# Cross-attention block followed by a routed mixture-of-experts layer with residuals

A Trainium2 kernel in raw Bass, and a series of changes to it. Each change is traced through the code, then its result is given.

The kernel runs four batches of 512 tokens through cross-attention and then a two-of-E expert layer with one shared unit. A Python list `PLAN` fixes the order of steps, and the tensor, scalar, vector and Pool engines each walk that list and act on the kinds that concern them, while the sync engine issues most loads and the stores. Matrix products go to eight PSUM banks: six rotate among the uses recorded in `uses`, and `po` and `pd` hold the attention sums, with `pd` also holding the expert sum. Every transfer of data is ordered by a semaphore: `bank_ready` tells that a bank is filled, `released` names the count that frees it, and named semaphores cover the SBUF buffers. Inside VectorE, `chain` makes an instruction wait for the one before it.

## The inputs

The reference program's inputs, by name, type and shape:

~~~text
x: float32 [4, 512, 128]
ctx_768: float32 [4, 77, 96]
L0_xattn_wq: float32 [128, 128]
L0_xattn_bq: float32 [128]
L0_xattn_wk: float32 [96, 128]
L0_xattn_bk: float32 [128]
L0_xattn_wv: float32 [96, 128]
L0_xattn_bv: float32 [128]
L0_xattn_wo: float32 [128, 128]
L0_xattn_bo: float32 [128]
L0_ffn_router_w: float32 [16, 128]
L0_ffn_router_bias: float32 [16]
L0_ffn_up_proj: float32 [16, 128, 64]
L0_ffn_gate_proj: float32 [16, 128, 64]
L0_ffn_down_proj: float32 [16, 64, 128]
L0_ffn_sh_gate: float32 [128, 128]
L0_ffn_sh_up: float32 [128, 128]
L0_ffn_sh_down: float32 [128, 128]
~~~

## The kernel

This version passes the check below.

~~~python
from contextlib import ExitStack
import concourse.bass as bass
from concourse import mybir
F32 = mybir.dt.float32
F32R = mybir.dt.float32r
U32 = mybir.dt.uint32
ALU = mybir.AluOpType
ACT = mybir.ActivationFunctionType
AX = mybir.AxisListType
P = 128
QUAD = 32
EPS = 1e-5
def build(nc, x, ctx_t, wq, bq, wk, wv, wo, bo, router_t, router_bias, up, gate, down,
          sh_gate_t, sh_up_t, sh_down_t, consts, v_mask_c, out):
    B, S, D = x.shape
    H, HD = 16, D // 16
    G, HG = 4, 4
    SK = ctx_t.shape[2]
    C1 = ctx_t.shape[0]
    GK = HG * SK
    KC = [(0, 104), (104, 206), (206, 308)]
    NJ = len(KC)
    T = S // P
    E, _, F = up.shape
    NP = E // 2
    NU = NP + 1
    SCALE = float(HD) ** -0.5
    assert D == P and GK == KC[-1][1] and 2 * F == P and HG * HD == QUAD
    ctx = ExitStack()
    with ctx:
        def sb(name, shape, dt=F32):
            return ctx.enter_context(nc.sbuf_tensor(name, shape, dt))
        def sem(name):
            return ctx.enter_context(nc.semaphore(name))
        x_sb = sb("x_sb", [P, B, T, D])
        x_bo = sb("x_bo", [P, B, T, D])
        x2 = sb("x2", [P, B, T, D])
        ctx_sb = sb("ctx_sb", [C1, B, SK])
        ctx_rep = sb("ctx_rep", [C1, B, HG, SK])
        cst = sb("cst", [P, consts.shape[1]])
        ident = cst[:, 0:P]
        k_mask = cst[:, P:P + G * HG].rearrange("p (g h) -> p g h", g=G)
        pair_rows = cst[:, P + G * HG:P + G * HG + E]
        iota = cst[:, P + G * HG + E:P + G * HG + 2 * E]
        v_mask = sb("v_mask", [P, NJ, D])
        wq_sb = sb("wq_sb", [P, G, P])
        wq_hi = sb("wq_hi", [P, G, P], F32R)
        wq_lo = sb("wq_lo", [P, G, P], F32R)
        bq_sb = sb("bq_sb", [P, G])
        wk_sb = sb("wk_sb", [C1, G, P])
        wv_sb = sb("wv_sb", [C1, D])
        wo_sb = sb("wo_sb", [P, D])
        bo_sb = sb("bo_sb", [P, D])
        rw_sb = sb("rw_sb", [P, E])
        rw_st = sb("rw_st", [P, 2, E], F32R)
        rb_sb = sb("rb_sb", [P, E])
        wg_sb = sb("wg_sb", [P, NU, P])
        wu_sb = sb("wu_sb", [P, NU, P])
        wg_hi = sb("wg_hi", [P, NU, P], F32R)
        wg_lo = sb("wg_lo", [P, NU, P], F32R)
        wu_hi = sb("wu_hi", [P, NU, P], F32R)
        wu_lo = sb("wu_lo", [P, NU, P], F32R)
        wd_sb = sb("wd_sb", [P, NU, D])
        sel = sb("sel", [P, E, F], F32R)
        k_st = sb("k_st", [P, G, B * SK], F32R)
        k_bd = sb("k_bd", [P, G, B, GK], F32R)
        v_bd = sb("v_bd", [P, B, NJ, D])
        stats = sb("stats", [P, 2, T, 6])
        mean_var = sb("mean_var", [P, 2, T, 2])
        var_eps = sb("var_eps", [P, 2, T])
        rstd = sb("rstd", [P, 2, T])
        minus_half = sb("minus_half", [P, T])
        xn = sb("xn", [P, 2, T, D])
        xt_hi = sb("xt_hi", [P, S], F32R)
        xt_lo = sb("xt_lo", [P, S], F32R)
        q_st = sb("q_st", [P, 2, G, S], F32R)
        neg_max = sb("neg_max", [P, T, H])
        max_st = sb("max_st", [P, T, P], F32R)
        probs = sb("probs", [P, 8, S])
        den_sb = sb("den_sb", [P, S])
        den_inv = sb("den_inv", [P, T, H])
        den_rep = sb("den_rep", [P, T, D])
        inv_t = sb("inv_t", [P, S])
        att_t = sb("att_t", [P, S])
        x2t_hi = sb("x2t_hi", [P, B * S], F32R)
        x2t_lo = sb("x2t_lo", [P, B * S], F32R)
        logits = sb("logits", [P, T, E])
        top_v = sb("top_v", [P, T, 8])
        top_i = sb("top_i", [P, T, 8], U32)
        top_f = sb("top_f", [P, T, 2])
        gap = sb("gap", [P, T])
        gap_exp = sb("gap_exp", [P, T])
        gap_sum = sb("gap_sum", [P, T])
        top_w = sb("top_w", [P, T, 2])
        picked = sb("picked", [P, T, 2, E])
        combine = sb("combine", [P, T, E])
        comb_st = sb("comb_st", [P, T, P], F32R)
        comb_t = sb("comb_t", [P, B * S], F32R)
        silu = sb("silu", [P, 2, S])
        hid_u = sb("hid_u", [P, 2, S])
        hid = sb("hid", [P, 3, S])
        y_sb = sb("y_sb", [P, 2, T, D])
        banks = [ctx.enter_context(nc.psum_tensor(f"bank{i}", [P, 512], F32)) for i in range(8)]
        po, pd = banks[6], banks[7]
        acc = pd
        names = ("consts", "v_mask", "ctx", "wk", "wv", "wq", "bq", "wo", "bo", "rw", "rb", "wgu", "wd")
        ld = {n: sem(f"ld_{n}") for n in names}
        ld_x = [sem(f"ld_x{b}") for b in range(B)]
        bank_ready = [sem(f"bank{k}_ready") for k in range(6)]
        dve_step = sem("dve_step")
        var_ready = [sem("var1_ready"), sem("var2_ready")]
        rstd_ready = [sem("rstd1_ready"), sem("rstd2_ready")]
        picked_ready = sem("picked_ready")
        zeroed = sem("zeroed")
        ctx_rep_ready = sem("ctx_rep_ready")
        wq_split = sem("wq_split")
        rw_split = sem("rw_split")
        k_hi_ready = sem("k_hi_ready")
        k_st_ready = sem("k_st_ready")
        k_bd_ready = sem("k_bd_ready")
        v_bd_ready = sem("v_bd_ready")
        stats_ready = [sem("stats1_ready"), sem("stats2_ready")]
        xn_ready = [sem("xn1_ready"), sem("xn2_ready")]
        x_bo_ready = sem("x_bo_ready")
        xt_hi_ready = sem("xt_hi_ready")
        xt_lo_ready = sem("xt_lo_ready")
        q_hi_ready = sem("q_hi_ready")
        q_lo_ready = sem("q_lo_ready")
        max_done = sem("max_done")
        max_st_ready = sem("max_st_ready")
        q_max_ready = sem("q_max_ready")
        exp_done = sem("exp_done")
        pv_done = sem("pv_done")
        den_copied = sem("den_copied")
        den_inv_ready = sem("den_inv_ready")
        den_rep_ready = sem("den_rep_ready")
        inv_t_ready = sem("inv_t_ready")
        att_ready = sem("att_ready")
        x2_ready = sem("x2_ready")
        x2t_hi_ready = sem("x2t_hi_ready")
        x2t_lo_ready = sem("x2t_lo_ready")
        router_read = sem("router_read")
        gap_ready = sem("gap_ready")
        gap_exp_ready = sem("gap_exp_ready")
        comb_st_ready = sem("comb_st_ready")
        comb_t_ready = sem("comb_t_ready")
        w_hi_ready = sem("w_hi_ready")
        w_lo_ready = sem("w_lo_ready")
        sel_ready = sem("sel_ready")
        silu_done = sem("silu_done")
        hid_u_done = sem("hid_u_done")
        hid_ready = sem("hid_ready")
        down_done = sem("down_done")
        y_ready = sem("y_ready")
        out_done = [sem("out_done_even"), sem("out_done_odd")]
        def projections(b):
            return [("norm", b, 0), ("xt", b, 0)] + [("q", b, g) for g in range(G)]
        def maxima(b):
            return [("sq", b, m) for m in range(T * G)]
        def place_maxima(b):
            return [("place_max", b, 0), ("max", b, 0)]
        def attention(b):
            steps = []
            for m in range(NJ * G):
                steps.append(("st", b, m))
                if m in (6, 10):
                    steps.append(("weigh", b, (m - 6) // G))
            return steps + [("weigh", b, NJ - 1), ("den_copy", b, 0)]
        def output(b):
            return [("den", b, 0), ("inv", b, 0), ("wo", b, 0), ("norm2", b, 0), ("x2t", b, 0), ("router", b, 0),
                    ("route", b, 0)]
        def combination(b):
            return [("gap_exp", b, 0), ("combine", b, 0), ("comb", b, 0)]
        def experts(n):
            steps = [("unit", n, 0)]
            for p in range(1, NU):
                steps += [("unit", n, p), ("down", n, p - 1)]
            return steps + [("down", n, NU - 1)]
        def weave(*tracks):
            placed = [(a + (z - a) * k / len(steps), n, step)
                      for n, (a, z, steps) in enumerate(tracks) for k, step in enumerate(steps)]
            return [step for _, _, step in sorted(placed, key=lambda x: x[:2])]
        PLAN = projections(0)[:1] + weave((0, 1, [("k", g, 0) for g in range(G)]), (.6, 1.3, projections(0)[1:2] + [("moments", 1, 0), ("k_bd", 0, 0)] + projections(0)[2:]))
        PLAN += weave((0, 1, maxima(0)), (0.0, 0.4, [("ctx_rep", b, 0) for b in range(B)]), (.3, .4, [("k_bd", 1, 0)]), (0, 1.2, projections(1)))
        PLAN += weave((0, 0.9, [("v", b, 0) for b in range(B)]), (0, 0.5, place_maxima(0)), (0, 0, maxima(1)[:4]))
        PLAN += weave((0, 1, attention(0)), (0, 0.95, maxima(1)[4:]), (.2, 0.2, [("moments", 2, 0), ("x_bo", 0, 0)]), (.2, .95, [("sel", 0, 0), ("k_bd", 2, 0), ("x_bo", 1, 0)]),
                      (.4, 1.0, [("split_gate", 0, 0), ("split_router", 0, 0), ("split_up", 0, 0)]))
        PLAN += place_maxima(1)[:1]
        PLAN += weave((.1, 1, attention(1)), (0, 1.1, output(0)), (0, 0.05, place_maxima(1)[1:]),
                      (0., .65, projections(2)), (.85, 1.3, combination(0)), (1., 1.3, experts(0)[:1]))
        PLAN += weave((0, 1, experts(0)[1:]), (0, .6, maxima(2)), (.7, .95, place_maxima(2)), (.05, 1.15, output(1)), (.75, 0.8, [("moments", 3, 0), ("k_bd", 3, 0), ("x_bo", 2, 0)]))
        PLAN += weave((0, 1, attention(2)), (0, .1, [("store", 0, 0)]), (0, 1.3, projections(3)), (0., .6, combination(1)))
        PLAN += weave((0, 1, experts(1)), (0, .6, maxima(3)), (.6, .85, place_maxima(3)), (.35, 1.15, output(2)), (.75, 0.8, [("x_bo", 3, 0)]))
        PLAN += weave((0, 1, attention(3)), (0, .1, [("store", 1, 0)]), (0., .7, combination(2)))
        PLAN += weave((0, 1, experts(2)), (0., .7, output(3)), (.7, 1.3, combination(3)), (.9, 1.3, experts(3)[:1]))
        PLAN += [("store", 2, 0)] + experts(3)[1:] + [("store", 3, 0)]
        SINGLE = ("k", "v", "xt", "q", "max", "den", "inv", "wo", "x2t", "router", "comb", "sq", "st")
        uses, bank_of, count_of, before = [], {}, {}, {}
        last_on = [None] * 6
        filled = [0] * 6
        for kind, b, g in PLAN:
            for use in ([("gate", b, g), ("up", b, g), ("spread", b, g)][:3 if g > 0 else 2] if kind == "unit" else
                        [(kind, b, g)] if kind in SINGLE else []):
                k = len(uses) % 6
                before[use] = last_on[k]
                last_on[k] = use
                filled[k] += 1
                bank_of[use], count_of[use] = k, filled[k]
                uses.append(use)
        def bank(*use):
            return banks[bank_of[use]]
        def filled_by(*use):
            return bank_ready[bank_of[use]], count_of[use]
        def released(kind, b, g):
            if kind == "up":
                return (hid_u_done, b * NP + g) if g > 0 else (hid_ready, b * NU + 1)
            return {"k": (k_st_ready, b + 1), "v": (v_bd_ready, b + 1), "comb": (comb_t_ready, b + 1),
                    "den": (den_inv_ready, b + 1), "xt": (xt_lo_ready, b + 1), "q": (q_lo_ready, b * G + g + 1),
                    "inv": (inv_t_ready, b + 1), "wo": (x2_ready, b + 1), "x2t": (x2t_lo_ready, b + 1),
                    "max": (q_max_ready, (b + 1) * G), "router": (router_read, b + 1),
                    "sq": (max_done, b * T * G + g + 1), "st": (exp_done, b * NJ * G + g + 1),
                    "gate": (silu_done, b * NU + g + 1), "spread": (hid_ready, b * NU + g + 1)}[kind]
        weighed_before = {n: sum(1 for s in PLAN[:PLAN.index(("down", n, 0))] if s[0] == "den_copy")
                          for n in range(B)}
        stored_before = {b: sum(1 for s in PLAN[:PLAN.index(("weigh", b, 0))] if s[0] == "store")
                         for b in range(B)}
        def quads(g):
            return [a for a in range(4) if a != g]
        block = ctx.enter_context(nc.Block())
        @block.sync
        def _(sp):
            sp.dma_start(ctx_sb[:], ctx_t).then_inc(ld["ctx"], 16)
            sp.dma_start(wk_sb[:], wk).then_inc(ld["wk"], 16)
            sp.dma_start(cst[:], consts).then_inc(ld["consts"], 16)
            sp.dma_start(bq_sb[:], bq).then_inc(ld["bq"], 16)
            sp.dma_start(wv_sb[:], wv).then_inc(ld["wv"], 16)
            sp.dma_start(v_mask[:], v_mask_c).then_inc(ld["v_mask"], 16)
            for b in range(1, B):
                sp.dma_start(x_sb[:, b], x[b].rearrange("(t p) d -> p t d", p=P)).then_inc(ld_x[b], 16)
            sp.dma_start(bo_sb[:], bo.partition_broadcast(P)).then_inc(ld["bo"], 16)
            sp.dma_start(wo_sb[:], wo).then_inc(ld["wo"], 16)
            sp.dma_start(rw_sb[:], router_t).then_inc(ld["rw"], 16)
            sp.dma_start(rb_sb[:], router_bias.partition_broadcast(P)).then_inc(ld["rb"], 16)
            sp.dma_start(wg_sb[:, 1:NU, :].rearrange("p n (a f) -> p (n a) f", a=2),
                         gate.rearrange("e d f -> d e f")).then_inc(ld["wgu"], 16)
            sp.dma_start(wg_sb[:, 0, :], sh_gate_t).then_inc(ld["wgu"], 16)
            sp.dma_start(wu_sb[:, 1:NU, :].rearrange("p n (a f) -> p (n a) f", a=2),
                         up.rearrange("e d f -> d e f")).then_inc(ld["wgu"], 16)
            sp.dma_start(wu_sb[:, 0, :], sh_up_t).then_inc(ld["wgu"], 16)
            sp.dma_start(wd_sb[:, 1:NU, :], down.rearrange("(n a) f d -> (a f) n d", a=2)).then_inc(ld["wd"], 16)
            sp.dma_start(wd_sb[:, 0, :], sh_down_t).then_inc(ld["wd"], 16)
            for n in range(B):
                sp.wait_ge(y_ready, n + 1)
                sp.dma_start(out[n].rearrange("(t p) d -> p t d", p=P), y_sb[:, n % 2])\
                    .then_inc(out_done[n % 2], 16)
            sp.wait_ge(out_done[0], 16 * (B // 2))
            sp.wait_ge(out_done[1], 16 * (B // 2))
        @block.gpsimd
        def _(pool):
            def inverse_root(which, n):
                pool.wait_ge(stats_ready[which], n + 1)
                nc.gpsimd.tensor_scalar(var_eps[:, which], mean_var[:, which, :, 1], EPS, None, ALU.add)\
                    .then_inc(var_ready[which], 1)
                pool.wait_ge(var_ready[which], n + 1)
                nc.gpsimd.tensor_tensor(rstd[:, which], var_eps[:, which], minus_half[:], ALU.pow)\
                    .then_inc(rstd_ready[which], 1)
            def expand_k(b):
                for g in range(G):
                    if b == 0:
                        pool.wait_ge(k_st_ready, g + 1)
                    keys = k_st[:, g, b * SK:(b + 1) * SK].bitcast(F32)
                    nc.gpsimd.tensor_tensor(
                        k_bd[:, g, b].rearrange("p (h k) -> p h k", h=HG),
                        keys.unsqueeze(1).to_broadcast([P, HG, SK]),
                        k_mask[:, g].unsqueeze(2).to_broadcast([P, HG, SK]), ALU.mult).then_inc(k_bd_ready, 1)
            def add_bo(b):
                pool.wait_ge(ld_x[b], 16)
                nc.gpsimd.tensor_tensor(x_bo[:, b], x_sb[:, b], bo_sb[:].unsqueeze(1).to_broadcast([P, T, D]),
                                        ALU.add).then_inc(x_bo_ready, 1)
            nc.gpsimd.memset(minus_half[:], -0.5).then_inc(zeroed, 1)
            nc.gpsimd.memset(max_st[:].bitcast(F32), 0.0).then_inc(zeroed, 1)
            nc.gpsimd.memset(comb_st[:].bitcast(F32), 0.0).then_inc(zeroed, 1)
            pool.wait_ge(zeroed, 3)
            inverse_root(0, 0)
            for kind, b, g in PLAN:
                if kind == "moments":
                    inverse_root(0, b)
                elif kind == "wo":
                    inverse_root(1, b)
                elif kind == "k_bd":
                    if b == 0:
                        pool.wait_ge(ld["consts"], 16)
                    expand_k(b)
                elif kind == "x_bo":
                    if b == 0:
                        pool.wait_ge(ld["bo"], 16)
                    add_bo(b)
                elif kind == "sel":
                    nc.gpsimd.tensor_copy(sel[:], pair_rows.unsqueeze(2).to_broadcast([P, E, F]))\
                        .then_inc(sel_ready, 1)
                elif kind == "split_gate":
                    pool.wait_ge(w_hi_ready, 1)
                    nc.gpsimd.tensor_tensor(wg_lo[:], wg_sb[:], wg_hi[:].bitcast(F32), ALU.subtract)\
                        .then_inc(w_lo_ready, 1)
                elif kind == "split_up":
                    pool.wait_ge(w_hi_ready, 2)
                    nc.gpsimd.tensor_tensor(wu_lo[:], wu_sb[:], wu_hi[:].bitcast(F32), ALU.subtract)\
                        .then_inc(w_lo_ready, 1)
        @block.scalar
        def _(act):
            def copy_bank(dst, *use, done):
                act.wait_ge(*filled_by(*use))
                nc.scalar.activation(dst, bank(*use)[:, 0:dst.shape[-1]], ACT.Copy).then_inc(done, 1)
            act.dma_start(x_sb[:, 0], x[0].rearrange("(t p) d -> p t d", p=P)).then_inc(ld_x[0], 16)
            act.dma_start(wq_sb[:], wq).then_inc(ld["wq"], 16)
            for kind, b, g in PLAN:
                if kind == "k":
                    copy_bank(k_st[:, b], "k", b, 0, done=k_hi_ready)
                elif kind == "xt":
                    copy_bank(xt_hi[:], "xt", b, 0, done=xt_hi_ready)
                elif kind == "q":
                    act.wait_ge(*filled_by("q", b, g))
                    if b == 0:
                        act.wait_ge(ld["bq"], 16)
                    nc.scalar.activation(q_st[:, b % 2, g], bank("q", b, g)[:, 0:S], ACT.Identity,
                                         bias=bq_sb[:, g:g + 1]).then_inc(q_hi_ready, 1)
                elif kind == "ctx_rep":
                    nc.scalar.activation(ctx_rep[:, b], ctx_sb[:, b].unsqueeze(1).to_broadcast([C1, HG, SK]),
                                         ACT.Copy).then_inc(ctx_rep_ready, 1)
                elif kind == "max":
                    act.wait_ge(*filled_by("max", b, 0))
                    for g in range(G):
                        a = slice(QUAD * g, QUAD * (g + 1))
                        nc.scalar.activation(q_st[a, b % 2, g], bank("max", b, 0)[a, 0:S], ACT.Copy)\
                            .then_inc(q_max_ready, 1)
                elif kind == "st":
                    e = b * NJ * G + g
                    rows = KC[g // G][1] - KC[g // G][0]
                    act.wait_ge(*filled_by("st", b, g))
                    if e >= 8:
                        act.wait_ge(pv_done, (e - 8) // G + 1)
                    nc.scalar.activation(probs[0:rows, e % 8], bank("st", b, g)[0:rows, :], ACT.Exp,
                                         scale=SCALE).then_inc(exp_done, 1)
                elif kind == "den_copy":
                    act.wait_ge(pv_done, NJ * (b + 1))
                    if b > 0:
                        act.wait_ge(*filled_by("den", b - 1, 0))
                    nc.scalar.activation(den_sb[:], pd[:], ACT.Copy).then_inc(den_copied, 1)
                elif kind == "inv":
                    copy_bank(inv_t[:], "inv", b, 0, done=inv_t_ready)
                elif kind == "x2t":
                    copy_bank(x2t_hi[:, b * S:(b + 1) * S], "x2t", b, 0, done=x2t_hi_ready)
                elif kind == "gap_exp":
                    act.wait_ge(gap_ready, b + 1)
                    nc.scalar.activation(gap_exp[:], gap[:], ACT.Exp).then_inc(gap_exp_ready, 1)
                elif kind == "comb":
                    copy_bank(comb_t[:, b * S:(b + 1) * S], "comb", b, 0, done=comb_t_ready)
                elif kind == "split_gate":
                    act.wait_ge(ld["wgu"], 64)
                    nc.scalar.activation(wg_hi[:], wg_sb[:], ACT.Copy).then_inc(w_hi_ready, 1)
                elif kind == "split_up":
                    nc.scalar.activation(wu_hi[:], wu_sb[:], ACT.Copy).then_inc(w_hi_ready, 1)
                elif kind == "unit":
                    u = b * NU + g
                    act.wait_ge(*filled_by("gate", b, g))
                    if u >= 2:
                        act.wait_ge(*released("up", *divmod(u - 2, NU)))
                    nc.scalar.activation(silu[:, u % 2], bank("gate", b, g)[:], ACT.Silu).then_inc(silu_done, 1)
        @block.vector
        def _(dve):
            steps = [0]
            def chain(ins):
                ins.then_inc(dve_step, 1)
                steps[0] += 1
                dve.wait_ge(dve_step, steps[0])
            def moments(which, n, src):
                for t in range(T):
                    ins = nc.vector.bn_stats(stats[:, which, t], src[:, n, t])
                chain(ins)
                for t in range(T):
                    ins = nc.vector.bn_aggr(mean_var[:, which, t], stats[:, which, t])
                ins.then_inc(stats_ready[which], 1)
            def normalise(which, n, src):
                dve.wait_ge(rstd_ready[which], n + 1)
                if n > 0:
                    dve.wait_ge(*filled_by(("xt", "x2t")[which], n - 1, 0))
                for t in range(T):
                    ins = nc.vector.tensor_scalar(xn[:, which, t], src[:, n, t], mean_var[:, which, t, 0:1],
                                                  rstd[:, which, t:t + 1], ALU.subtract, ALU.mult)
                ins.then_inc(xn_ready[which], 1)
            def low_part(dst, hi, *use, hi_ready, done):
                dve.wait_ge(hi_ready, use[1] + 1)
                nc.vector.tensor_tensor(dst, bank(*use)[:, 0:S], hi.bitcast(F32), ALU.subtract).then_inc(done, 1)
            def expert(n, p):
                u = n * NU + p
                dve.wait_ge(silu_done, u + 1)
                dve.wait_ge(*filled_by("up", n, p))
                if u >= 3:
                    dve.wait_ge(down_done, u - 2)
                if p > 0:
                    nc.vector.tensor_tensor(hid_u[:, u % 2], bank("up", n, p)[:], silu[:, u % 2], ALU.mult)\
                        .then_inc(hid_u_done, 1)
                    dve.wait_ge(hid_u_done, n * NP + p)
                    dve.wait_ge(*filled_by("spread", n, p))
                    nc.vector.tensor_tensor(hid[:, u % 3], bank("spread", n, p)[:], hid_u[:, u % 2], ALU.mult)\
                        .then_inc(hid_ready, 1)
                else:
                    nc.vector.tensor_tensor(hid[:, u % 3], bank("up", n, p)[:], silu[:, u % 2], ALU.mult)\
                        .then_inc(hid_ready, 1)
            def route(b):
                dve.wait_ge(*filled_by("router", b, 0))
                if b == 0:
                    dve.wait_ge(ld["rb"], 16)
                parts = bank("router", b, 0)[:, 0:T * 2 * E].rearrange("p (t a e) -> p t a e", a=2, e=E)
                chain(nc.vector.tensor_tensor(logits[:], parts[:, :, 0], rb_sb[:].unsqueeze(1)
                                              .to_broadcast([P, T, E]), ALU.add))
                nc.vector.tensor_tensor(logits[:], parts[:, :, 1], logits[:], ALU.add).then_inc(router_read, 1)
                dve.wait_ge(router_read, b + 1)
                for t in range(T):
                    ins = nc.vector.max(top_v[:, t], logits[:, t])
                chain(ins)
                nc.vector.tensor_tensor(gap[:], top_v[:, :, 1], top_v[:, :, 0], ALU.subtract)\
                    .then_inc(gap_ready, 1)
                for t in range(T):
                    ins = nc.vector.max_index(top_i[:, t], top_v[:, t], logits[:, t])
                chain(ins)
                chain(nc.vector.tensor_copy(top_f[:], top_i[:, :, 0:2]))
                nc.vector.tensor_tensor(
                    picked[:], iota.unsqueeze(1).to_broadcast([P, 2 * T, E])
                    .rearrange("p (t a) e -> p t a e", a=2),
                    top_f[:].unsqueeze(3).to_broadcast([P, T, 2, E]), ALU.is_equal).then_inc(picked_ready, 1)
            def combine_weights(b):
                dve.wait_ge(gap_exp_ready, b + 1)
                chain(nc.vector.tensor_scalar(gap_sum[:], gap_exp[:], 1.0, None, ALU.add))
                chain(nc.vector.reciprocal(top_w[:, :, 0], gap_sum[:]))
                chain(nc.vector.tensor_tensor(top_w[:, :, 1], gap_exp[:], top_w[:, :, 0], ALU.mult))
                dve.wait_ge(picked_ready, b + 1)
                chain(nc.vector.tensor_tensor(picked[:], picked[:],
                                              top_w[:].unsqueeze(3).to_broadcast([P, T, 2, E]), ALU.mult))
                chain(nc.vector.tensor_tensor(combine[:], picked[:, :, 0], picked[:, :, 1], ALU.add))
                chain(nc.vector.tensor_copy(comb_st[:, :, 0:E], combine[:]))
                nc.vector.tensor_tensor(comb_st[:, :, QUAD:QUAD + E], combine[:],
                                        comb_st[:, :, 0:E].bitcast(F32), ALU.subtract).then_inc(comb_st_ready, 1)
            def row_maximum(b, m):
                t, g = m // G, m % G
                if b > 0 and m == 0:
                    dve.wait_ge(max_st_ready, b)
                dve.wait_ge(*filled_by("sq", b, m))
                nc.vector.tensor_reduce(neg_max[:, t, g * HG:(g + 1) * HG],
                                        bank("sq", b, m)[:, 0:GK].rearrange("p (h k) -> p h k", h=HG),
                                        AX.X, ALU.max, negate=True).then_inc(max_done, 1)
            def place_maximum(b):
                dve.wait_ge(max_done, (b + 1) * T * G)
                if b > 0:
                    dve.wait_ge(*filled_by("max", b - 1, 0))
                heads = neg_max[:].rearrange("p t (g h) -> p t g h", g=G)
                placed = max_st[:].rearrange("p t (g c) -> p t g c", g=G)
                chain(nc.vector.tensor_copy(placed[:, :, :, 0:HG], heads))
                nc.vector.tensor_tensor(placed[:, :, :, HG:2 * HG], heads, placed[:, :, :, 0:HG].bitcast(F32),
                                        ALU.subtract).then_inc(max_st_ready, 1)
            def store(n):
                dve.wait_ge(down_done, (n + 1) * NU)
                if n >= 2:
                    dve.wait_ge(out_done[n % 2], 16 * (n // 2))
                nc.vector.tensor_tensor(y_sb[:, n % 2].rearrange("p t d -> p (t d)"), acc[:],
                                        x2[:, n].rearrange("p t d -> p (t d)"), ALU.add).then_inc(y_ready, 1)
            dve.wait_ge(ld_x[0], 16)
            moments(0, 0, x_sb)
            dve.wait_ge(ld["wq"], 16)
            chain(nc.vector.tensor_copy(wq_hi[:], wq_sb[:]))
            nc.vector.tensor_tensor(wq_lo[:], wq_sb[:], wq_hi[:].bitcast(F32), ALU.subtract).then_inc(wq_split, 1)
            dve.wait_ge(zeroed, 3)
            for kind, b, g in PLAN:
                if kind == "k":
                    a = slice(QUAD * quads(b)[2], QUAD * quads(b)[2] + QUAD)
                    dve.wait_ge(k_hi_ready, b + 1)
                    nc.vector.tensor_tensor(k_st[a, b], bank("k", b, 0)[a, 0:B * SK], k_st[a, b].bitcast(F32),
                                            ALU.subtract).then_inc(k_st_ready, 1)
                elif kind == "v":
                    if b == 0:
                        dve.wait_ge(ld["v_mask"], 16)
                    dve.wait_ge(*filled_by("v", b, 0))
                    for j, (a, z) in enumerate(KC):
                        ins = nc.vector.tensor_tensor(v_bd[0:z - a, b, j], v_mask[0:z - a, j],
                                                      bank("v", b, 0)[0:z - a, j * D:(j + 1) * D], ALU.mult)
                    ins.then_inc(v_bd_ready, 1)
                elif kind == "moments":
                    dve.wait_ge(ld_x[b], 16)
                    moments(0, b, x_sb)
                elif kind == "norm":
                    normalise(0, b, x_sb)
                elif kind == "xt":
                    low_part(xt_lo[:], xt_hi[:], "xt", b, 0, hi_ready=xt_hi_ready, done=xt_lo_ready)
                elif kind == "q":
                    a = slice(QUAD * quads(g)[1], QUAD * quads(g)[1] + QUAD)
                    dve.wait_ge(q_hi_ready, b * G + g + 1)
                    nc.vector.scalar_tensor_tensor(
                        out=q_st[a, b % 2, g], in0=bank("q", b, g)[a, 0:S], scalar=bq_sb[a, g:g + 1],
                        in1=q_st[a, b % 2, g].bitcast(F32), op0=ALU.add, op1=ALU.subtract).then_inc(q_lo_ready, 1)
                elif kind == "sq":
                    row_maximum(b, g)
                elif kind == "place_max":
                    place_maximum(b)
                elif kind == "den":
                    dve.wait_ge(*filled_by("den", b, 0))
                    nc.vector.reciprocal(den_inv[:].rearrange("p t h -> p (t h)"),
                                         bank("den", b, 0)[:].rearrange("p (n d) -> p n d", d=HD)[:, :, 0])\
                        .then_inc(den_inv_ready, 1)
                    dve.wait_ge(den_inv_ready, b + 1)
                    nc.vector.tensor_copy(den_rep[:].rearrange("p t (h d) -> p (t h) d", d=HD),
                                          den_inv[:].rearrange("p t h -> p (t h)").unsqueeze(2)
                                          .to_broadcast([P, T * H, HD])).then_inc(den_rep_ready, 1)
                elif kind == "inv":
                    dve.wait_ge(inv_t_ready, b + 1)
                    nc.vector.tensor_tensor(att_t[:], po[:], inv_t[:], ALU.mult).then_inc(att_ready, 1)
                elif kind == "wo":
                    dve.wait_ge(*filled_by("wo", b, 0))
                    dve.wait_ge(x_bo_ready, b + 1)
                    nc.vector.tensor_tensor(x2[:, b].rearrange("p t d -> p (t d)"), bank("wo", b, 0)[:],
                                            x_bo[:, b].rearrange("p t d -> p (t d)"), ALU.add)\
                        .then_inc(x2_ready, 1)
                    dve.wait_ge(x2_ready, b + 1)
                    moments(1, b, x2)
                elif kind == "norm2":
                    normalise(1, b, x2)
                elif kind == "x2t":
                    low_part(x2t_lo[:, b * S:(b + 1) * S], x2t_hi[:, b * S:(b + 1) * S], "x2t", b, 0,
                             hi_ready=x2t_hi_ready, done=x2t_lo_ready)
                elif kind == "split_router":
                    dve.wait_ge(ld["rw"], 16)
                    chain(nc.vector.tensor_copy(rw_st[:, 0], rw_sb[:]))
                    nc.vector.tensor_tensor(rw_st[:, 1], rw_sb[:], rw_st[:, 0].bitcast(F32), ALU.subtract)\
                        .then_inc(rw_split, 1)
                elif kind == "route":
                    route(b)
                elif kind == "combine":
                    combine_weights(b)
                elif kind == "unit":
                    expert(b, g)
                elif kind == "store":
                    store(b)
        @block.tensor
        def _(pe):
            def take(*use):
                if before[use]:
                    pe.wait_ge(*released(*before[use]))
                return banks[bank_of[use]], bank_ready[bank_of[use]]
            def transposes(src, *use):
                ps, ready = take(*use)
                for t in range(T):
                    ins = nc.tensor.transpose(ps[:, t * P:(t + 1) * P], src(t), ident)
                ins.then_inc(ready, 1)
            def gate_up(n, p):
                tok = slice(n * S, (n + 1) * S)
                for kind, hi, lo in (("gate", wg_hi, wg_lo), ("up", wu_hi, wu_lo)):
                    ps, ready = take(kind, n, p)
                    nc.tensor.matmul(ps[:], hi[:, p], x2t_hi[:, tok], start=True, stop=False)
                    nc.tensor.matmul(ps[:], hi[:, p], x2t_lo[:, tok], start=False, stop=False)
                    nc.tensor.matmul(ps[:], lo[:, p], x2t_hi[:, tok], start=False, stop=True).then_inc(ready, 1)
                if p > 0:
                    ps, ready = take("spread", n, p)
                    if p == 1:
                        pe.wait_ge(comb_t_ready, n + 1)
                    nc.tensor.matmul(ps[:], sel[:, 2 * p - 2:2 * p].rearrange("p e f -> p (e f)"),
                                     comb_t[:, tok], start=True, stop=True).then_inc(ready, 1)
            def down_proj(n, p):
                u = n * NU + p
                if p == 0:
                    pe.wait_ge(den_copied, weighed_before[n])
                    if n > 0:
                        pe.wait_ge(y_ready, n)
                pe.wait_ge(hid_ready, u + 1)
                for t in range(T):
                    ins = nc.tensor.matmul(acc[:, t * D:(t + 1) * D], hid[:, u % 3, t * P:(t + 1) * P],
                                           wd_sb[:, p], start=(p == 0 and t == 0), stop=(p == NU - 1),
                                           skip_group_check=True)
                ins.then_inc(down_done, 1)
            pe.wait_ge(ld["ctx"], 16)
            pe.wait_ge(ld["wk"], 16)
            for kind, b, g in PLAN:
                if kind == "k":
                    ps, ready = take("k", b, 0)
                    nc.tensor.matmul(ps[:, 0:B * SK], wk_sb[:, b], ctx_sb[:].rearrange("c b k -> c (b k)"),
                                     start=True, stop=True).then_inc(ready, 1)
                elif kind == "xt":
                    if b == 0:
                        pe.wait_ge(ld["consts"], 16)
                    pe.wait_ge(xn_ready[0], b + 1)
                    transposes(lambda t: xn[:, 0, t], "xt", b, 0)
                elif kind == "v":
                    ps, ready = take("v", b, 0)
                    pe.wait_ge(ctx_rep_ready, b + 1)
                    if b == 0:
                        pe.wait_ge(ld["wv"], 16)
                    for j, (a, z) in enumerate(KC):
                        ins = nc.tensor.matmul(ps[0:z - a, j * D:(j + 1) * D],
                                               ctx_rep[:, b].rearrange("c h k -> c (h k)")[:, a:z], wv_sb[:],
                                               start=True, stop=True)
                    ins.then_inc(ready, 1)
                elif kind == "q":
                    ps, ready = take("q", b, g)
                    if b == 0 and g == 0:
                        pe.wait_ge(wq_split, 1)
                    pe.wait_ge(xt_hi_ready, b + 1)
                    nc.tensor.matmul(ps[:, 0:S], wq_hi[:, g], xt_hi[:], start=True, stop=False)
                    nc.tensor.matmul(ps[:, 0:S], wq_lo[:, g], xt_hi[:], start=False, stop=False)
                    pe.wait_ge(xt_lo_ready, b + 1)
                    nc.tensor.matmul(ps[:, 0:S], wq_hi[:, g], xt_lo[:], start=False, stop=True).then_inc(ready, 1)
                elif kind == "sq":
                    t, gr = g // G, g % G
                    ps, ready = take("sq", b, g)
                    if t == 0:
                        pe.wait_ge(q_lo_ready, b * G + gr + 1)
                        pe.wait_ge(k_bd_ready, b * G + gr + 1)
                    nc.tensor.matmul(ps[:, 0:GK], q_st[:, b % 2, gr, t * P:(t + 1) * P], k_bd[:, gr, b],
                                     start=True, stop=True).then_inc(ready, 1)
                elif kind == "max":
                    pe.wait_ge(max_st_ready, b + 1)
                    transposes(lambda t: max_st[:, t].bitcast(F32), "max", b, 0)
                elif kind == "st":
                    j, gr = g // G, g % G
                    a, z = KC[j]
                    ps, ready = take("st", b, g)
                    if j == 0:
                        pe.wait_ge(q_max_ready, b * G + gr + 1)
                    nc.tensor.matmul(ps[0:z - a, :], k_bd[:, gr, b, a:z], q_st[:, b % 2, gr],
                                     start=True, stop=True).then_inc(ready, 1)
                elif kind == "weigh":
                    a, z = KC[g]
                    if g == 0:
                        pe.wait_ge(v_bd_ready, b + 1)
                        if b > 0:
                            pe.wait_ge(den_copied, b)
                            pe.wait_ge(att_ready, b)
                        if stored_before[b]:
                            pe.wait_ge(y_ready, stored_before[b])
                    for out_ps, lhs in ((po, v_bd[0:z - a, b, g]), (pd, v_mask[0:z - a, g])):
                        for gr in range(G):
                            e = b * NJ * G + g * G + gr
                            pe.wait_ge(exp_done, e + 1)
                            q = slice(QUAD * gr, QUAD * (gr + 1))
                            ins = nc.tensor.matmul(out_ps[q, :], lhs[:, q], probs[0:z - a, e % 8],
                                                   start=(g == 0), stop=(g == NJ - 1))
                    ins.then_inc(pv_done, 1)
                elif kind == "den":
                    pe.wait_ge(den_copied, b + 1)
                    transposes(lambda t: den_sb[:, t * P:(t + 1) * P], "den", b, 0)
                elif kind == "inv":
                    pe.wait_ge(den_rep_ready, b + 1)
                    transposes(lambda t: den_rep[:, t], "inv", b, 0)
                elif kind == "wo":
                    ps, ready = take("wo", b, 0)
                    if b == 0:
                        pe.wait_ge(ld["wo"], 16)
                    pe.wait_ge(att_ready, b + 1)
                    for t in range(T):
                        ins = nc.tensor.matmul(ps[:, t * D:(t + 1) * D], att_t[:, t * P:(t + 1) * P], wo_sb[:],
                                               start=True, stop=True)
                    ins.then_inc(ready, 1)
                elif kind == "x2t":
                    pe.wait_ge(xn_ready[1], b + 1)
                    transposes(lambda t: xn[:, 1, t], "x2t", b, 0)
                elif kind == "router":
                    ps, ready = take("router", b, 0)
                    if b == 0:
                        pe.wait_ge(rw_split, 1)
                    pe.wait_ge(x2t_hi_ready, b + 1)
                    pe.wait_ge(x2t_lo_ready, b + 1)
                    for t in range(T):
                        tok = slice(b * S + t * P, b * S + (t + 1) * P)
                        nc.tensor.matmul(ps[:, t * 2 * E:t * 2 * E + E], x2t_lo[:, tok], rw_st[:, 0],
                                         start=True, stop=False, skip_group_check=True)
                        ins = nc.tensor.matmul(ps[:, t * 2 * E:(t + 1) * 2 * E], x2t_hi[:, tok],
                                               rw_st[:].rearrange("p a e -> p (a e)"), start=False, stop=True,
                                               skip_group_check=True)
                    ins.then_inc(ready, 1)
                elif kind == "comb":
                    pe.wait_ge(comb_st_ready, b + 1)
                    transposes(lambda t: comb_st[:, t].bitcast(F32), "comb", b, 0)
                elif kind == "unit":
                    if b == 0 and g == 0:
                        pe.wait_ge(w_lo_ready, 2)
                        pe.wait_ge(sel_ready, 1)
                        pe.wait_ge(ld["wd"], 32)
                    gate_up(b, g)
                elif kind == "down":
                    down_proj(b, g)
_ARGS = ["x", "ctx_t", "wq", "bq", "wk", "wv", "wo", "bo", "router_t", "router_bias", "up", "gate", "down",
         "sh_gate_t", "sh_up_t", "sh_down_t", "consts", "v_mask"]
def kernel(**inputs):
    import numpy as np
    from concourse import bacc
    from concourse.bass_utils import run_bass_kernel_spmd
    a = {n.replace("L0_xattn_", "").replace("L0_ffn_", ""): np.asarray(v) for n, v in inputs.items()}
    x, y = a["x"], a["ctx_768"]
    B, SK, C = y.shape
    D = x.shape[2]
    E = a["up_proj"].shape[0]
    QUAD, G, HG, P = 32, 4, 4, 128
    HD = D // (G * HG)
    chunks = [(0, 104), (104, 206), (206, 308)]
    ctx_t = np.ones((C + 1, B, SK), x.dtype)
    ctx_t[:C] = y.transpose(2, 0, 1)
    wq = np.zeros((D, G, P), x.dtype)
    bq = np.zeros((P, G), x.dtype)
    wk = np.zeros((C + 1, G, P), x.dtype)
    for g in range(G):
        cols = slice(QUAD * g, QUAD * (g + 1))
        for a4 in range(4):
            here = slice(QUAD * a4, QUAD * (a4 + 1))
            if a4 != g:
                wq[:, g, here] = a["wq"][:, cols]
                bq[here, g] = a["bq"][cols]
                wk[:C, g, here] = a["wk"][:, cols]
                wk[C, g, here] = a["bk"][cols]
            else:
                wk[C, g, here] = 1.0
    wv = np.concatenate([a["wv"], a["bv"][None]], 0)
    row = np.arange(P)
    k_mask = np.zeros((P, G, HG), x.dtype)
    for g in range(G):
        for h in range(HG):
            k_mask[:, g, h] = (row % QUAD) // HD == h
            own = row // QUAD == g
            k_mask[own, g, h] = ((row % QUAD) % HG == h)[own] & ((row % QUAD) < 2 * HG)[own]
    v_mask = np.zeros((P, len(chunks), D), x.dtype)
    for j, (lo, hi) in enumerate(chunks):
        for r in range(hi - lo):
            v_mask[r, j] = (np.arange(D) % QUAD) // HD == (lo + r) // SK
    pair_rows = np.zeros((P, E), x.dtype)
    for e in range(E):
        pair_rows[e, e] = pair_rows[QUAD + e, e] = 1.0
    iota = np.tile(np.arange(E, dtype=x.dtype), (P, 1))
    consts = np.concatenate([np.eye(P, dtype=x.dtype), k_mask.reshape(P, -1), pair_rows, iota], 1)
    laid = {
        "x": x, "ctx_t": ctx_t, "wq": wq, "bq": bq, "wk": wk, "wv": wv, "wo": a["wo"], "bo": a["bo"],
        "router_t": a["router_w"].T, "router_bias": a["router_bias"], "up": a["up_proj"], "gate": a["gate_proj"],
        "down": a["down_proj"], "sh_gate_t": a["sh_gate"].T, "sh_up_t": a["sh_up"].T, "sh_down_t": a["sh_down"].T,
        "consts": consts, "v_mask": v_mask,
    }
    nc = bacc.Bacc("TRN2", target_bir_lowering=False, num_devices=1)
    arrays, aps = {}, []
    for name in _ARGS:
        arr = np.ascontiguousarray(laid[name])
        arrays[f"in_{name}"] = arr
        aps.append(nc.dram_tensor(f"in_{name}", arr.shape, mybir.dt.from_np(arr.dtype), kind="ExternalInput").ap())
    aps.append(nc.dram_tensor("out_y", x.shape, F32, kind="ExternalOutput").ap())
    build(nc, *aps)
    r = run_bass_kernel_spmd(nc, [arrays], core_ids=[0])
    return r.results[0]["out_y"]
~~~

## The check

Each version is built for the chip and then run in the instruction-level simulator with its race detector on. The run must end, and the outputs must be finite and agree with the reference within bounds. A version can fail by a data race (a PSUM bank conflict among them), a semaphore race, a deadlock, NaN or inf, wrong values, a read of memory that it has not written, or a refusal by the build. The simulator fills memory that was never written with NaN and refuses most reads of bytes that still belong to an earlier tile.

## Change 1, to the kernel above

~~~diff
--- before.py
+++ after.py
@@ -282,30 +282,28 @@
             nc.gpsimd.memset(comb_st[:].bitcast(F32), 0.0).then_inc(zeroed, 1)
             pool.wait_ge(zeroed, 3)
             inverse_root(0, 0)
-            for kind, b, g in PLAN:
-                if kind == "moments":
-                    inverse_root(0, b)
-                elif kind == "wo":
-                    inverse_root(1, b)
-                elif kind == "k_bd":
-                    if b == 0:
-                        pool.wait_ge(ld["consts"], 16)
-                    expand_k(b)
-                elif kind == "x_bo":
-                    if b == 0:
-                        pool.wait_ge(ld["bo"], 16)
-                    add_bo(b)
-                elif kind == "sel":
-                    nc.gpsimd.tensor_copy(sel[:], pair_rows.unsqueeze(2).to_broadcast([P, E, F]))\
-                        .then_inc(sel_ready, 1)
-                elif kind == "split_gate":
-                    pool.wait_ge(w_hi_ready, 1)
-                    nc.gpsimd.tensor_tensor(wg_lo[:], wg_sb[:], wg_hi[:].bitcast(F32), ALU.subtract)\
-                        .then_inc(w_lo_ready, 1)
-                elif kind == "split_up":
-                    pool.wait_ge(w_hi_ready, 2)
-                    nc.gpsimd.tensor_tensor(wu_lo[:], wu_sb[:], wu_hi[:].bitcast(F32), ALU.subtract)\
-                        .then_inc(w_lo_ready, 1)
+            pool.wait_ge(ld["consts"], 16)
+            expand_k(0)
+            inverse_root(0, 1)
+            expand_k(1)
+            pool.wait_ge(ld["bo"], 16)
+            add_bo(0)
+            nc.gpsimd.tensor_copy(sel[:], pair_rows.unsqueeze(2).to_broadcast([P, E, F])).then_inc(sel_ready, 1)
+            pool.wait_ge(w_hi_ready, 1)
+            nc.gpsimd.tensor_tensor(wg_lo[:], wg_sb[:], wg_hi[:].bitcast(F32), ALU.subtract).then_inc(w_lo_ready, 1)
+            inverse_root(0, 2)
+            inverse_root(1, 0)
+            pool.wait_ge(w_hi_ready, 2)
+            nc.gpsimd.tensor_tensor(wu_lo[:], wu_sb[:], wu_hi[:].bitcast(F32), ALU.subtract).then_inc(w_lo_ready, 1)
+            expand_k(2)
+            add_bo(1)
+            inverse_root(1, 1)
+            inverse_root(0, 3)
+            expand_k(3)
+            add_bo(2)
+            add_bo(3)
+            for b in range(2, B):
+                inverse_root(1, b)
         @block.scalar
         def _(act):
             def copy_bank(dst, *use, done):
@@ -324,9 +322,9 @@
                         act.wait_ge(ld["bq"], 16)
                     nc.scalar.activation(q_st[:, b % 2, g], bank("q", b, g)[:, 0:S], ACT.Identity,
                                          bias=bq_sb[:, g:g + 1]).then_inc(q_hi_ready, 1)
-                elif kind == "ctx_rep":
-                    nc.scalar.activation(ctx_rep[:, b], ctx_sb[:, b].unsqueeze(1).to_broadcast([C1, HG, SK]),
-                                         ACT.Copy).then_inc(ctx_rep_ready, 1)
+                    if b == 0:
+                        nc.scalar.activation(ctx_rep[:, g], ctx_sb[:, g].unsqueeze(1).to_broadcast([C1, HG, SK]),
+                                             ACT.Copy).then_inc(ctx_rep_ready, 1)
                 elif kind == "max":
                     act.wait_ge(*filled_by("max", b, 0))
                     for g in range(G):
~~~

The Pool engine's work is written out in a fixed order instead of following `PLAN`, and the ScalarE copies into `ctx_rep` move into the `q` branch for batch 0. Two things are to be checked: whether every wait in the new Pool order is met without needing Pool work queued behind it, and whether `ctx_sb` is known to have landed before ScalarE copies it into `ctx_rep`.

Apart from its own `zeroed` and `var_ready`, raised by work ahead in its queue, Pool waits only on loads, VectorE's `k_st_ready` and `stats_ready`, and ScalarE's `w_hi_ready`. `expand_k(0)` and `inverse_root(0, 1)` need `k` steps and `("moments", 1, 0)`, which ask Pool only for `zeroed` 3 and `rstd_ready[0]` 1, both queued ahead. `w_hi_ready` 1 comes in the group of `attention(0)`; the steps up to there need `k_bd_ready` up to 8 and `rstd_ready[0]` 2, both queued ahead. `inverse_root(0, 2)` precedes `inverse_root(1, 0)`, as `("norm", 2, 0)` precedes `("wo", 0, 0)`. `w_lo_ready` 2 is first wanted at `("unit", 0, 0)`, after that step. `expand_k(2)` and `add_bo(1)` stand before the wait for `("wo", 1, 0)`; `expand_k(3)`, `add_bo(2)` and `add_bo(3)` stand before those for batches 2 and 3. `inverse_root(0, 3)` stands between the waits for `("wo", 1, 0)` and `("wo", 2, 0)`, as `("moments", 3, 0)` and `("norm", 3, 0)` do in `PLAN`. No wait needs Pool work behind it.

ScalarE copies `ctx_sb[:, g]` after `act.wait_ge(*filled_by("q", b, g))`. That count comes from a completed TensorE matmul, and TensorE passes `pe.wait_ge(ld["ctx"], 16)` ahead of its loop, so the load has landed. G and B are both 4: `ctx_rep_ready` at `b + 1` means slot `b` is written.

Verdict: it passes the check.

Result: the version passed the check.

## Change 2, to the kernel above

~~~diff
--- before.py
+++ after.py
@@ -102,7 +102,6 @@
         y_sb = sb("y_sb", [P, 2, T, D])
         banks = [ctx.enter_context(nc.psum_tensor(f"bank{i}", [P, 512], F32)) for i in range(8)]
         po, pd = banks[6], banks[7]
-        acc = pd
         names = ("consts", "v_mask", "ctx", "wk", "wv", "wq", "bq", "wo", "bo", "rw", "rb", "wgu", "wd")
         ld = {n: sem(f"ld_{n}") for n in names}
         ld_x = [sem(f"ld_x{b}") for b in range(B)]
@@ -224,6 +223,10 @@
                           for n in range(B)}
         stored_before = {b: sum(1 for s in PLAN[:PLAN.index(("weigh", b, 0))] if s[0] == "store")
                          for b in range(B)}
+        def shares(u):
+            return [slice(0, S // 2), slice(S // 2, S)] if u == B * NU - 1 else [slice(0, S)]
+        def acc_of(n, t):
+            return po if n == B - 1 and t >= T // 2 else pd
         def quads(g):
             return [a for a in range(4) if a != g]
         block = ctx.enter_context(nc.Block())
@@ -250,11 +253,13 @@
             sp.dma_start(wd_sb[:, 1:NU, :], down.rearrange("(n a) f d -> (a f) n d", a=2)).then_inc(ld["wd"], 16)
             sp.dma_start(wd_sb[:, 0, :], sh_down_t).then_inc(ld["wd"], 16)
             for n in range(B):
-                sp.wait_ge(y_ready, n + 1)
-                sp.dma_start(out[n].rearrange("(t p) d -> p t d", p=P), y_sb[:, n % 2])\
-                    .then_inc(out_done[n % 2], 16)
+                for k, tok in enumerate(shares((n + 1) * NU - 1)):
+                    sp.wait_ge(y_ready, n + 1 + k)
+                    tiles = slice(tok.start // P, tok.stop // P)
+                    sp.dma_start(out[n].rearrange("(t p) d -> p t d", p=P)[:, tiles], y_sb[:, n % 2, tiles])\
+                        .then_inc(out_done[n % 2], 16)
             sp.wait_ge(out_done[0], 16 * (B // 2))
-            sp.wait_ge(out_done[1], 16 * (B // 2))
+            sp.wait_ge(out_done[1], 16 * (B // 2 + 1))
         @block.gpsimd
         def _(pool):
             def inverse_root(which, n):
@@ -397,16 +402,17 @@
                 dve.wait_ge(*filled_by("up", n, p))
                 if u >= 3:
                     dve.wait_ge(down_done, u - 2)
-                if p > 0:
-                    nc.vector.tensor_tensor(hid_u[:, u % 2], bank("up", n, p)[:], silu[:, u % 2], ALU.mult)\
-                        .then_inc(hid_u_done, 1)
-                    dve.wait_ge(hid_u_done, n * NP + p)
-                    dve.wait_ge(*filled_by("spread", n, p))
-                    nc.vector.tensor_tensor(hid[:, u % 3], bank("spread", n, p)[:], hid_u[:, u % 2], ALU.mult)\
-                        .then_inc(hid_ready, 1)
-                else:
+                if p == 0:
                     nc.vector.tensor_tensor(hid[:, u % 3], bank("up", n, p)[:], silu[:, u % 2], ALU.mult)\
                         .then_inc(hid_ready, 1)
+                for k, tok in enumerate(shares(u) if p > 0 else []):
+                    nc.vector.tensor_tensor(hid_u[:, u % 2, tok], bank("up", n, p)[:, tok], silu[:, u % 2, tok],
+                                            ALU.mult).then_inc(hid_u_done, 1)
+                    dve.wait_ge(hid_u_done, n * NP + p + k)
+                    if k == 0:
+                        dve.wait_ge(*filled_by("spread", n, p))
+                    nc.vector.tensor_tensor(hid[:, u % 3, tok], bank("spread", n, p)[:, tok], hid_u[:, u % 2, tok],
+                                            ALU.mult).then_inc(hid_ready, 1)
             def route(b):
                 dve.wait_ge(*filled_by("router", b, 0))
                 if b == 0:
@@ -459,11 +465,14 @@
                 nc.vector.tensor_tensor(placed[:, :, :, HG:2 * HG], heads, placed[:, :, :, 0:HG].bitcast(F32),
                                         ALU.subtract).then_inc(max_st_ready, 1)
             def store(n):
-                dve.wait_ge(down_done, (n + 1) * NU)
                 if n >= 2:
                     dve.wait_ge(out_done[n % 2], 16 * (n // 2))
-                nc.vector.tensor_tensor(y_sb[:, n % 2].rearrange("p t d -> p (t d)"), acc[:],
-                                        x2[:, n].rearrange("p t d -> p (t d)"), ALU.add).then_inc(y_ready, 1)
+                for k, tok in enumerate(shares((n + 1) * NU - 1)):
+                    dve.wait_ge(down_done, (n + 1) * NU + k)
+                    nc.vector.tensor_tensor(y_sb[:, n % 2].rearrange("p t d -> p (t d)")[:, tok],
+                                            acc_of(n, tok.start // P)[:, tok],
+                                            x2[:, n].rearrange("p t d -> p (t d)")[:, tok], ALU.add)\
+                        .then_inc(y_ready, 1)
             dve.wait_ge(ld_x[0], 16)
             moments(0, 0, x_sb)
             dve.wait_ge(ld["wq"], 16)
@@ -569,12 +578,16 @@
                     pe.wait_ge(den_copied, weighed_before[n])
                     if n > 0:
                         pe.wait_ge(y_ready, n)
-                pe.wait_ge(hid_ready, u + 1)
-                for t in range(T):
-                    ins = nc.tensor.matmul(acc[:, t * D:(t + 1) * D], hid[:, u % 3, t * P:(t + 1) * P],
-                                           wd_sb[:, p], start=(p == 0 and t == 0), stop=(p == NU - 1),
-                                           skip_group_check=True)
-                ins.then_inc(down_done, 1)
+                    if n == B - 1:
+                        pe.wait_ge(att_ready, B)
+                for k, tok in enumerate(shares(u)):
+                    pe.wait_ge(hid_ready, u + 1 + k)
+                    for t in range(tok.start // P, tok.stop // P):
+                        ins = nc.tensor.matmul(acc_of(n, t)[:, t * D:(t + 1) * D], hid[:, u % 3, t * P:(t + 1) * P],
+                                               wd_sb[:, p], start=(p == 0 and (t == 0 or acc_of(n, t) is not acc_of(n, t - 1))),
+                                               stop=(p == NU - 1),
+                                               skip_group_check=True)
+                    ins.then_inc(down_done, 1)
             pe.wait_ge(ld["ctx"], 16)
             pe.wait_ge(ld["wk"], 16)
             for kind, b, g in PLAN:
~~~

The last expert unit and its store are split into two token halves, and the last batch's second half accumulates in `po` instead of `pd`. Two things are to be checked: whether the counts waited on `hid_u_done`, `hid_ready`, `down_done`, `y_ready` and `out_done` match the doubled increments, and whether `po` has no pending reader and opens its own accumulation when `down_proj` first writes it.

`shares` splits only unit 4*NU - 1. Before it `hid_u_done` stands at 4*NP - 1 and `hid_ready` at 4*NU - 1. Its halves raise them to 4*NP, 4*NP + 1 and 4*NU, 4*NU + 1, which `n * NP + p + k` and `u + 1 + k` ask for. `down_done` goes to 4*NU and 4*NU + 1, as `(n + 1) * NU + k` asks, and `y_ready` to 4 and 5, as `n + 1 + k` asks. The odd DMAs are one for batch 1 and two for batch 3, so 48, which is `16 * (B // 2 + 1)`; the even ones give 32.

The last earlier reader of `po` is the `att_t` product of batch 3, which raises `att_ready` to 4; `pe.wait_ge(att_ready, B)` precedes the first new write. With T = 4, `start` is set at `t` 0 on `pd` and `t` 2 on `po`. The Trainium skill's PSUM page says such a matmul clears the written bits of its whole bank over the quadrants written, here all four, so `t` 3 overwrites and later units add.

Verdict: it passes the check.

Result: the version passed the check.

## Change 3, on top of change 2

~~~diff
--- before.py
+++ after.py
@@ -478,6 +478,7 @@
             dve.wait_ge(ld["wq"], 16)
             chain(nc.vector.tensor_copy(wq_hi[:], wq_sb[:]))
             nc.vector.tensor_tensor(wq_lo[:], wq_sb[:], wq_hi[:].bitcast(F32), ALU.subtract).then_inc(wq_split, 1)
+            normalise(0, 0, x_sb)
             dve.wait_ge(zeroed, 3)
             for kind, b, g in PLAN:
                 if kind == "k":
@@ -490,8 +491,8 @@
                         dve.wait_ge(ld["v_mask"], 16)
                     dve.wait_ge(*filled_by("v", b, 0))
                     for j, (a, z) in enumerate(KC):
-                        ins = nc.vector.tensor_tensor(v_bd[0:z - a, b, j], v_mask[0:z - a, j],
-                                                      bank("v", b, 0)[0:z - a, j * D:(j + 1) * D], ALU.mult)
+                        ins = nc.vector.tensor_tensor(v_bd[0:z - a, b, j], bank("v", b, 0)[0:z - a, j * D:(j + 1) * D],
+                                                      v_mask[0:z - a, j], ALU.mult)
                     ins.then_inc(v_bd_ready, 1)
                 elif kind == "moments":
                     dve.wait_ge(ld_x[b], 16)
~~~

A call `normalise(0, 0, x_sb)` is added before VectorE's wait on `zeroed`, and the two inputs of the `v_bd` product are exchanged. Two things are to be checked: whether `xn_ready[0]` reaches `b + 1` only when `xn` holds batch `b` with no write outstanding, and whether the `v_bd` product is legal and unchanged with the PSUM bank as first input.

`PLAN` begins with `projections(0)[:1]`, which is `("norm", 0, 0)`, so VectorE now runs `normalise(0, 0, x_sb)` twice. Each call issues four `tensor_scalar` writes, `xn[:, 0, 0]` to `xn[:, 0, 3]`, and only the fourth carries an increment. Between the calls stand `dve.wait_ge(zeroed, 3)`, met by Pool, and a wait on `rstd_ready[0]` that is already met; `if n > 0:` is false. The newest VectorE completion waited for is the chained `wq_hi` copy, ahead of both calls. The second write of `xn[:, 0, 0]` is therefore not ordered after the first.

The extra call also lifts `xn_ready[0]` to 2 for batch 0, so TensorE's wait for batch 1 can pass before batch 1 is normalised. That fault lies later in `PLAN`; the double write is met at its first step.

The `v_bd` product has one PSUM input, which VectorE allows. Both inputs start at partition 0 and multiplication commutes, so that place holds. The race is on `xn`.

Verdict: it fails with a data race.

Result: the version failed with a data race.

~~~text
RaceCondition: Single-core race (core 0)
WRITE(xn) without proper synchronization with prior op WRITE(xn) which is DVE instruction #11, but this WRITE is only synchronized with DVE instructions through #9.
Prior Instruction I-541 : DVE TensorScalarPtr wait:S[rstd1_ready]>=1 out=[dt.float32@xn_set:[[1024, 128], [1, 128]]] in=[dt.float32@x_sb_set:[[2048, 128], [1, 128]], dt.float32@mean_var_set:[[16, 128], [1, 1]], dt.float32@rstd_set:[[8, 128], [1, 1]]] op0=AluOpType.subtract reverse0=False op1=AluOpType.mult reverse1=False apply_transpose=False is_tensor_scalar_addr=False is_scalar_tensor_tensor=False is_tensor_tensor_scan=False negate_second_output=False 
[cut]
~~~

## Change 4, on top of change 2

~~~diff
--- before.py
+++ after.py
@@ -253,13 +253,11 @@
             sp.dma_start(wd_sb[:, 1:NU, :], down.rearrange("(n a) f d -> (a f) n d", a=2)).then_inc(ld["wd"], 16)
             sp.dma_start(wd_sb[:, 0, :], sh_down_t).then_inc(ld["wd"], 16)
             for n in range(B):
-                for k, tok in enumerate(shares((n + 1) * NU - 1)):
-                    sp.wait_ge(y_ready, n + 1 + k)
-                    tiles = slice(tok.start // P, tok.stop // P)
-                    sp.dma_start(out[n].rearrange("(t p) d -> p t d", p=P)[:, tiles], y_sb[:, n % 2, tiles])\
-                        .then_inc(out_done[n % 2], 16)
+                sp.wait_ge(y_ready, n + 1)
+                sp.dma_start(out[n].rearrange("(t p) d -> p t d", p=P), y_sb[:, n % 2])\
+                    .then_inc(out_done[n % 2], 16)
             sp.wait_ge(out_done[0], 16 * (B // 2))
-            sp.wait_ge(out_done[1], 16 * (B // 2 + 1))
+            sp.wait_ge(out_done[1], 16 * (B // 2))
         @block.gpsimd
         def _(pool):
             def inverse_root(which, n):
~~~

The sync engine again sends each batch's output in one DMA after a single wait on `y_ready`, and its final wait on `out_done[1]` is lowered to `16 * (B // 2)`. Two things are to be checked: whether the final `out_done` waits equal the total increments of the DMAs issued, and whether `y_ready` at `n + 1` means that every tile of `y_sb[:, n % 2]` is written, for every batch.

`PLAN` covers batches 0 to 3, so `B // 2` is 2. The loop issues one DMA per batch: batches 0 and 2 add 32 to `out_done[0]`, and batches 1 and 3 add 32 to `out_done[1]`. Both final waits ask for 32, so the totals agree.

For batches 0 to 2 `shares` returns one slice, and a single add writes the whole slot before `y_ready` reaches `n + 1`. For batch 3 it returns two. The first add writes tokens 0 to 255 and raises `y_ready` from 3 to 4; the second writes tokens 256 to 511 and raises it to 5. `sp.wait_ge(y_ready, n + 1)` asks for 4, and the DMA then reads all four tiles of `y_sb[:, 1]`.

The second add waits only on `down_done` at 4*NU + 1, from TensorE. The earlier wait for `out_done[1]` at 16 covers only batch 1's DMA. So the DMA's read of tiles 2 and 3 and the add's write of them are unordered, and the transfer can carry batch 1's values into `out[3]`.

Verdict: it fails with a data race.

Result: the version failed with a data race.

~~~text
RaceCondition: Single-core race (core 0)
WRITE(y_sb) without proper synchronization with prior op READ(y_sb) that updates out_done_odd to 32, but this WRITE only waited on out_done_odd >= 16. The prior op is SDMA packets on HWDGE queue of SP (qSPDynamicHW) engines 0,1,2,3,4,5,6,7,8,9,10,11,12,13,14,15 (#22 on engine 0).
Prior Instruction I-78 :  SP DMACopy wait:S[y_ready]>=4 out=[dt.float32@out_y_set+196608:[[128, 128], [16384, 4], [1, 128]]] in=[dt.float32@y_sb_set+512:[[1024, 128], [128, 4], [1, 128]]] queue=qSPDynamicHW mode=Copy oob_is_err=True cce_op=AluOpType.bypass single_packet=False ant_dge_precooked=True  update:S[out_done_odd]+=16
[cut]
~~~

## Change 5, to the kernel above

~~~diff
--- before.py
+++ after.py
@@ -451,8 +451,6 @@
                                         AX.X, ALU.max, negate=True).then_inc(max_done, 1)
             def place_maximum(b):
                 dve.wait_ge(max_done, (b + 1) * T * G)
-                if b > 0:
-                    dve.wait_ge(*filled_by("max", b - 1, 0))
                 heads = neg_max[:].rearrange("p t (g h) -> p t g h", g=G)
                 placed = max_st[:].rearrange("p t (g c) -> p t g c", g=G)
                 chain(nc.vector.tensor_copy(placed[:, :, :, 0:HG], heads))
@@ -469,6 +467,7 @@
             dve.wait_ge(ld["wq"], 16)
             chain(nc.vector.tensor_copy(wq_hi[:], wq_sb[:]))
             nc.vector.tensor_tensor(wq_lo[:], wq_sb[:], wq_hi[:].bitcast(F32), ALU.subtract).then_inc(wq_split, 1)
+            normalise(0, 0, x_sb)
             dve.wait_ge(zeroed, 3)
             for kind, b, g in PLAN:
                 if kind == "k":
~~~

`place_maximum` no longer waits for the previous batch's `max` transposes, and a call `normalise(0, 0, x_sb)` is added before VectorE's wait on `zeroed`. Two things are to be checked: whether the transposes of batch `b - 1` have finished reading `max_st` before `place_maximum(b)` rewrites it, and whether `xn_ready[0]` reaches `b + 1` only when `xn` holds batch `b` with no write outstanding.

`place_maximum(b)` still waits for `max_done` at `(b + 1) * T * G`. The last of those counts comes from `row_maximum(b, 15)`, which first waited for TensorE's `("sq", b, 15)`. In `PLAN`, `("max", 0, 0)` shares a group with only the first four of `maxima(1)`, and the other twelve come in the next group; `("max", 1, 0)` and `("max", 2, 0)` stand in groups before `maxima(2)` and `maxima(3)`. The Trainium skill's TensorE page says matmuls complete in program order, and a transpose is a matmul. The old transposes have therefore read `max_st`, and this place holds.

`PLAN` opens with `("norm", 0, 0)`, so the added line makes VectorE run `normalise(0, 0, x_sb)` twice. Between the calls stand only waits on `zeroed` and `rstd_ready[0]`, both signalled by Pool. The newest VectorE completion waited for is the `wq_hi` copy, ahead of both calls, so two writes of `xn[:, 0, 0]` are unordered. `xn_ready[0]` also reaches 2 for batch 0, letting TensorE's batch 1 wait pass early; that read comes later in `PLAN` than the double write.

Verdict: it fails with a data race.

Result: the version failed with a data race.

~~~text
RaceCondition: Single-core race (core 0)
WRITE(xn) without proper synchronization with prior op WRITE(xn) which is DVE instruction #11, but this WRITE is only synchronized with DVE instructions through #9.
Prior Instruction I-539 : DVE TensorScalarPtr wait:S[rstd1_ready]>=1 out=[dt.float32@xn_set:[[1024, 128], [1, 128]]] in=[dt.float32@x_sb_set:[[2048, 128], [1, 128]], dt.float32@mean_var_set:[[16, 128], [1, 1]], dt.float32@rstd_set:[[8, 128], [1, 1]]] op0=AluOpType.subtract reverse0=False op1=AluOpType.mult reverse1=False apply_transpose=False is_tensor_scalar_addr=False is_scalar_tensor_tensor=False is_tensor_tensor_scan=False negate_second_output=False 
[cut]
~~~

## Change 6, on top of change 2

~~~diff
--- before.py
+++ after.py
@@ -102,6 +102,7 @@
         y_sb = sb("y_sb", [P, 2, T, D])
         banks = [ctx.enter_context(nc.psum_tensor(f"bank{i}", [P, 512], F32)) for i in range(8)]
         po, pd = banks[6], banks[7]
+        acc = pd
         names = ("consts", "v_mask", "ctx", "wk", "wv", "wq", "bq", "wo", "bo", "rw", "rb", "wgu", "wd")
         ld = {n: sem(f"ld_{n}") for n in names}
         ld_x = [sem(f"ld_x{b}") for b in range(B)]
@@ -225,8 +226,6 @@
                          for b in range(B)}
         def shares(u):
             return [slice(0, S // 2), slice(S // 2, S)] if u == B * NU - 1 else [slice(0, S)]
-        def acc_of(n, t):
-            return po if n == B - 1 and t >= T // 2 else pd
         def quads(g):
             return [a for a in range(4) if a != g]
         block = ctx.enter_context(nc.Block())
@@ -469,8 +468,7 @@
                     dve.wait_ge(out_done[n % 2], 16 * (n // 2))
                 for k, tok in enumerate(shares((n + 1) * NU - 1)):
                     dve.wait_ge(down_done, (n + 1) * NU + k)
-                    nc.vector.tensor_tensor(y_sb[:, n % 2].rearrange("p t d -> p (t d)")[:, tok],
-                                            acc_of(n, tok.start // P)[:, tok],
+                    nc.vector.tensor_tensor(y_sb[:, n % 2].rearrange("p t d -> p (t d)")[:, tok], acc[:, tok],
                                             x2[:, n].rearrange("p t d -> p (t d)")[:, tok], ALU.add)\
                         .then_inc(y_ready, 1)
             dve.wait_ge(ld_x[0], 16)
@@ -583,9 +581,8 @@
                 for k, tok in enumerate(shares(u)):
                     pe.wait_ge(hid_ready, u + 1 + k)
                     for t in range(tok.start // P, tok.stop // P):
-                        ins = nc.tensor.matmul(acc_of(n, t)[:, t * D:(t + 1) * D], hid[:, u % 3, t * P:(t + 1) * P],
-                                               wd_sb[:, p], start=(p == 0 and (t == 0 or acc_of(n, t) is not acc_of(n, t - 1))),
-                                               stop=(p == NU - 1),
+                        ins = nc.tensor.matmul(acc[:, t * D:(t + 1) * D], hid[:, u % 3, t * P:(t + 1) * P],
+                                               wd_sb[:, p], start=(p == 0 and t == 0), stop=(p == NU - 1),
                                                skip_group_check=True)
                     ins.then_inc(down_done, 1)
             pe.wait_ge(ld["ctx"], 16)
~~~

The helper `acc_of` is removed, so both token halves of the last batch accumulate in `pd`, and `start` is set only for `t == 0` of the first unit. Two things are to be checked: whether that single `start` serves all the column ranges of `pd`, and whether VectorE's read of the first half in `store` is kept apart from TensorE's second-half writes to the same bank.

With `start=(p == 0 and t == 0)`, one matmul per batch starts the sum. The Trainium skill's PSUM page says that such a matmul clears the written bits of its whole 2 KiB bank over the quadrants it writes, and the output spans 128 partitions. In the first unit `t` 1 to 3 find clear bits and overwrite, and later units add. One `start` serves all 512 columns.

In the last unit VectorE's `expert` raises `hid_ready` to 4*NU and then 4*NU + 1, and `store` follows on its queue. TensorE writes `pd` columns 0 to 255 after the first count and raises `down_done` to 4*NU. VectorE's first add then reads `acc[:, tok]`, columns 0 to 255 of `pd`. TensorE's next share waits only for `hid_ready` at 4*NU + 1, signalled by an instruction ahead of that read in VectorE's queue, and writes columns 256 to 511 of `pd`.

Nothing orders this write after the read. The columns differ, but both touch one bank in all four quadrants, where two engines may not meet; a colliding read can return wrong data.

Verdict: it fails with a data race.

Result: the version failed with a data race.

~~~text
PsumBankConflict: PSUM bank conflict (core 0): PE WRITE(bank7) and the earlier DVE READ(bank7) both use PSUM bank 7, partitions 0-31, and nothing orders them: the earlier instruction is DVE instruction #382 and engine PE is only synchronized with DVE instructions through #381. Two engines may not access one 2048-byte PSUM bank within the same 32-partition quadrant at the same time, reads included and whether or not their bytes overlap (here partitions 0-127 on DVE and 0-127 on PE): the bank is one single-ported RAM per partition and the hardware does not arbitrate. On trn2 the NEFF runs to completion and NRT reports TRAINIUM_NC_ERROR_TYPE_PSUM_COLLISION (NRT_EXEC_COMPLETED_WITH_ERR, code 1004), a colliding read can return corrupted data and a colliding Activation or DVE write is mostly dropped; measured for every pairing of a PE write, an Activation read or write and a DVE read or write in one block, clean across quadrants and across banks. Order the two with a semaphore wait, or put them on different banks. (neuron-cc's scheduler fences such pairs, in a pass concourse does not run; Tile serializes the accesses to each PSUM bank.)
[cut]
~~~
